# A change to a kernel

A Trainium2 kernel in raw Bass. Each change is traced through the code before it is run; then its result is given, and at the end why.

## The inputs

From the reference program:

~~~python
kernel_name = 'mk_conv_preact_d2_conv_nchw128_3c73a5'
~~~

The reference program's inputs, by name, type and shape:

~~~text
x: float32 [8, 128, 256, 256]
L0_conv_theta_s: float32 [128, 2]
L0_conv_w_dw: float32 [128]
L0_conv_w_pw: float32 [128, 128]
L1_conv_w_c1: float32 [128, 512]
L1_conv_b_c1: float32 [128]
L1_conv_bn1_g: float32 [128]
L1_conv_bn1_b: float32 [128]
L1_conv_dw_w: float32 [128, 1, 3, 3]
L1_conv_dw_b: float32 [128]
L1_conv_gn_g: float32 [128]
L1_conv_gn_b: float32 [128]
L1_conv_pw1_w: float32 [128, 128]
L1_conv_pw1_b: float32 [128]
L1_conv_pw2_w: float32 [128, 128]
L1_conv_pw2_b: float32 [128]
L1_conv_w_c2: float32 [512, 128]
L1_conv_b_c2: float32 [512]
L1_conv_bn2_g: float32 [512]
L1_conv_bn2_b: float32 [512]
~~~

## The kernel

This version passes the check below. Parts that the changes do not touch are left out, as marked.

~~~python
from contextlib import ExitStack
import concourse.bass as bass
from concourse import mybir
F32 = mybir.dt.float32
BF16 = mybir.dt.bfloat16
ALU = mybir.AluOpType
ACT = mybir.ActivationFunctionType
P = 128
B, H, W = 8, 256, 256
HH, HW = H // 2, W // 2
G = 4
BANK = 512
ROWS = 8
CH = ROWS * W
NCH = H // ROWS
SLOTS = 4
NG = NCH // SLOTS
HC = CH // 4
# ... lines 19 to 26 stand in the diff
assert HC == BANK and NCH % SLOTS == 0 and TILE == 2 * BANK
def preact_kernel(nc, x, theta_s, w_dw, w_pwT, w_c1T, b_c1, bn1_g, bn1_b, dw_w, dw_b, gn_g, gn_b,
                  pw1_wT, pw1_b, pw2_wT, pw2_b, w_c2T, b_c2, bn2_g, bn2_b, out):
    x1_dram = nc.dram_tensor("x1_dram", (B * NCH, P, CH), F32, kind="Internal").ap()
    y1_dram = nc.dram_tensor("y1_dram", (B * NT, P, TILE), F32, kind="Internal").ap()
    h2_dram = nc.dram_tensor("h2_dram", (B * NT, P, TILE), F32, kind="Internal").ap()
    with ExitStack() as ctx:
        def sb(name, shape, dt=F32):
            return ctx.enter_context(nc.sbuf_tensor(name, shape, dt))
        def sem(name):
            return ctx.enter_context(nc.semaphore(name))
        ident = sb("ident", [P, P])
        group_mean = sb("group_mean", [P, P])
        all_mean = sb("all_mean", [P, P])
# ... lines 41 to 48 left out
        taps = sb("taps", [P, 9])
        tap_diag = sb("tap_diag", [P, len(PE_TAPS), P])
        bdw = sb("bdw", [P, 1])
        gn = sb("gn", [P, 2])
        pw1T = sb("pw1T", [P, P])
        bpw1 = sb("bpw1", [P, 1])
        pw2T = sb("pw2T", [P, P])
        bpw2 = sb("bpw2", [P, 1])
        c2T = sb("c2T", [P, 4, P])
# ... lines 58 to 68 left out
        scale0, scale0r, q0, bias0 = (small[:, k:k + 1] for k in range(8, 12))
        pad_u = small[:, 12:13]
        q1, bias1, h_scale, h_bias = (small[:, k:k + 1] for k in range(13, 17))
        ln_scale, ln_shift, bias_pw1, h2_mean = (small[:, k:k + 1] for k in range(17, 21))
# ... lines 73 to 78 left out
        w_pw1b = sb("w_pw1b", [P, P])
        stats_x = sb("stats_x", [P, NCH * 4 * 6])
        sums_x1 = sb("sums_x1", [P, 2, NCH])
        stats_y1 = sb("stats_y1", [P, B * NCH * 6])
        stats_o = sb("stats_o", [P, NT * 2 * 6])
        gram = sb("gram", [P, P + 1])
# ... lines 85 to 87 left out
        def cut(n):
            at[0] += n
            assert at[0] <= 38500
            return arena[:, at[0] - n:at[0]]
        ring = cut((SLOTS * ROWS + 2) * W).rearrange("p (r c) -> p r c", c=W)
# ... lines 93 to 98 stand in the diff
        h_pad = cut((HH + 2) * (HW + 2)).rearrange("p (r c) -> p r c", c=HW + 2)
        o_all = cut(HH * HW).rearrange("p (r c) -> p r c", c=HW)
        y1_in = o_in = [cut(TILE) for _ in range(2)]
        a_buf = [cut(BANK) for _ in range(2)]
        h2_buf = [cut(BANK) for _ in range(2)]
        hT_buf = [cut(4 * (P + 1)).rearrange("p (k c) -> p k c", k=4) for _ in range(2)]
        at[0] = (SLOTS * ROWS + 2) * W
        h2_in = [cut(TILE) for _ in range(2)]
        g_buf = [cut(4 * HC).rearrange("p (q n) -> p q n", q=4) for _ in range(2)]
# ... lines 108 to 119 stand in the diff
        vec_ready, vec_done = sem("vec_ready"), sem("vec_done")
        shift_ready, c1_ready = sem("shift_ready"), sem("c1_ready")
# ... lines 122 to 134 stand in the diff
        hT_done, hT_ready = sem("hT_done"), sem("hT_ready")
        gram_done, gram_added = sem("gram_done"), sem("gram_added")
        c2_done, g_ready, s_done = sem("c2_done"), sem("g_ready"), sem("s_done")
        x1_stored = [sem(f"x1_stored{k}") for k in range(2)]
        y1_stored = [sem(f"y1_stored{k}") for k in range(2)]
        h2_stored = [sem(f"h2_stored{k}") for k in range(2)]
        out_stored = [sem(f"out_stored{s}") for s in range(SLOTS)]
        def nth(t, back=0):
            return t + (1 + LEAD - back)
        CONSTS = 7
        PARAMS = [(theta[:, :], theta_s), (wdw[:, :], w_dw), (pwT[:, :], w_pwT), (c1T[:, :, :], w_c1T),
                  (bc1[:, :], b_c1), (bn1[:, 0:1], bn1_g), (bn1[:, 1:2], bn1_b), (taps[:, :], dw_w),
                  (bdw[:, :], dw_b), (gn[:, 0:1], gn_g), (gn[:, 1:2], gn_b), (pw1T[:, :], pw1_wT),
                  (bpw1[:, :], pw1_b), (pw2T[:, :], pw2_wT), (bpw2[:, :], pw2_b), (c2T[:, :, :], w_c2T),
                  (bc2[:, :], b_c2), (bn2[:, 0, :], bn2_g), (bn2[:, 1, :], bn2_b)]
        def wait_alone(eng, value, *sems):
            for s_ in sems:
                eng.wait_ge(s_, value)
            eng.sem_inc(passed, 1)
        block = ctx.enter_context(nc.Block())
        @block.sync
# ... lines 156 to 202 stand in the diff
            def load_output_group(g):
                for s in range(SLOTS):
                    if s % 2 == 0:
                        sp.wait_ge(c2_done, nth(g * SLOTS + s, SLOTS - 1))
                        sp.dma_start(h2_in[s // 2], h2_dram[g * 2 + s // 2]).then_inc(h2_loaded[s // 2], 16)
                    if not isinstance(g, int):
                        sp.wait_ge(out_stored[s], g * 16)
# ... lines 210 to 217 left out
        def _(pool):
# ... lines 219 to 231 left out
            with pool.Fori(0, B) as b:
                with pool.Fori(0, NG) as g:
                    for s in range(SLOTS):
                        pool.wait_ge(out_ready, b * NCH + g * SLOTS + (s + 1))
                        pool.dma_start(out[b, :, bass.ds((g * SLOTS + s) * CH, CH)]
                                       .rearrange("p (r c) -> p r c", c=W), slot(s)).then_inc(out_stored[s], 16)
        @block.scalar
# ... lines 239 to 257 stand in the diff
                    k = s // 2
                    act.wait_ge(c1_done, nth(t))
                    if s % 2 == 0:
                        act.wait_ge(y1_stored[k], b * (16 * NG) + g * 16 + 16)
                        act.wait_ge(y1_counted, nth(t, SLOTS - 1))
                    nc.scalar.activation(y1_out[k][:, (s % 2) * HC:(s % 2 + 1) * HC], ps[:, s, :],
                                         ACT.Identity, bias=bias1).then_inc(y1_ready, 1)
                    if s % 2 == 1:
                        act.wait_ge(y1_ready, nth(t))
# ... lines 267 to 301 stand in the diff
            with act.Fori(0, B * NCH // 2) as i:
                for k in range(2):
                    act.wait_ge(c2_done, nth(i * 2 + k))
                    act.wait_ge(s_done, nth(i * 2 + k, 2))
                    for q in range(4):
                        last = nc.scalar.activation(g_buf[k][:, q, :], ps[:, 4 * k + q, :], ACT.Gelu,
                                                    bias=z_bias[:, q:q + 1], scale=z_scale[:, q:q + 1])
                    last.then_inc(g_ready, 1)
        @block.tensor
        def _(pe):
            mm = nc.tensor.matmul
            for counter in (conv_done, c1_done, dw_done, pw1_done, pw2_done, hT_done, gram_done, c2_done):
                pe.sem_inc(counter, LEAD)
            def channel_means(n, weights):
                pe.wait_ge(mom_ready, n)
                mm(ps_small[:, 0:2], weights[:, :], mom, start=True, stop=True).then_inc(gmom_ready, 1)
            def vector_product(n, weights, vec):
                pe.wait_ge(vec_ready, n)
                mm(ps_small[:, 4:5], weights, vec, start=True, stop=True).then_inc(vec_done, 1)
            def shift_group(b, g):
                for s in range(SLOTS):
# ... lines 323 to 399 stand in the diff
            mm(ps[:, 1, 0:P], h2_mean_row[:, 0, :], h2_mean_row[:, 1, :], start=True, stop=True).then_inc(cov_done, 1)
            pe.wait_ge(cov_ready, 3)
            mm(ps[:, 2, :], gram[:, 0:P], c2T[:, :, :], start=True, stop=True)
            for q in range(4):
                last = mm(ps[:, 3, q:q + 1], c2T[:, q, :], h2_mean, start=True, stop=True)
            last.then_inc(cov_done, 1)
            pe.wait_ge(cov_ready, 4)
            for q in range(4):
                last = mm(ps[:, 4, q:q + 1], cov_w[:, q, :], ones[:, 0:1], start=True, stop=True)
            last.then_inc(cov_done, 1)
            pe.wait_ge(bn2_ready, 1)
            with pe.Fori(0, B * NG) as g:
                for s in range(SLOTS):
# ... lines 413 to 415 left out
                    pe.wait_ge(g_ready, nth(g * SLOTS + s, 2))
                    for q in range(4):
                        last = mm(ps[:, 4 * k + q, :], c2T[:, q, :], h2_in[s // 2][:, k * HC:(k + 1) * HC],
                                  start=True, stop=True)
                    last.then_inc(c2_done, 1)
# ... lines 421 to 427 stand in the diff
                steps[0], steps[1] = base, 0
            def done(ins):
                steps[1] += 1
# ... lines 431 to 472 left out
            tt(c1H[:, 1, :], cov_w[:, 0, :], cov_w[:, 2, :], ALU.subtract)
            tt(c1H[:, 2, :], cov_w[:, 1, :], cov_w[:, 3, :], ALU.add)
            done(tt(c1H[:, 3, :], cov_w[:, 1, :], cov_w[:, 3, :], ALU.subtract))
            done(ts(c1H[:, :, :], c1H[:, :, :], 0.5, None, ALU.mult))
            for n, (dy, dx) in enumerate(PE_TAPS):
                ts(tap_diag[:, n, :], ident[:, :], taps[:, 3 * dy + dx:3 * dy + dx + 1], None, ALU.mult)
            nc.vector.memset(gram[:, :], 0.0).then_inc(setup_done, 1)
# ... lines 480 to 498 stand in the diff
                    op0=ALU.mult, op1=ALU.add).then_inc(u_up, 1)
# ... lines 500 to 532 stand in the diff
                    op0=ALU.mult, op1=ALU.add).then_inc(mom_ready, 1)
                normaliser(b * 2 + 1, b * 2 + 1)
                done(tt(scale0, center_w, rstd, ALU.mult))
                done(tt(scale0r, scale0, right, ALU.mult))
                done(tt(q0, wdw[:, :], rstd, ALU.mult))
                tt(q0, q0, gmom[:, 0:1], ALU.mult).then_inc(vec_ready, 1)
                ts(w_center[:, :], pwT[:, :], scale0, None, ALU.mult)
                ts(w_right[:, :], pwT[:, :], scale0r, None, ALU.mult)
                done(tt(pad_u, gmom[:, 0:1], inv_center_y, ALU.mult))
                for k in range(2):
                    for col in (0, W + 1):
                        ts(u_buf[k][:, :, col], ones[:, 0:ROWS], pad_u, None, ALU.mult)
                done(pad_row(0))
# ... lines 546 to 559 stand in the diff
                ts(mom, mom, 1.0 / (H * W), None, ALU.mult).then_inc(mom_ready, 1)
                normaliser(b * 2 + 2, b * 2 + 2)
                tt(q1, rstd, gmom[:, 0:1], ALU.mult).then_inc(vec_ready, 1)
                done(ts(w_c1b[:, :, :], c1H[:, :, :], rstd, None, ALU.mult))
                dve.wait_ge(vec_done, b * 2 + 2)
                stt(out=bias1, in0=ps_small[:, 4:5], scalar=-2.0, in1=bc1[:, :],
                    op0=ALU.mult, op1=ALU.add).then_inc(c1_ready, 1)
                with dve.Fori(0, NG) as g:
                    for s in range(SLOTS):
                        t = b * NCH + g * SLOTS + s
                        dve.wait_ge(y1_ready, nth(t))
# ... lines 571 to 576 stand in the diff
            done(nc.vector.bn_aggr(mom, stats_y1[:, :]))
            done(ts(tmp, mom[:, 1:2], 1.0, None, ALU.mult))
            root(2 * B + 1)
            done(tt(h_scale, bn1[:, 0:1], rstd, ALU.mult))
            done(tt(tmp, mom[:, 0:1], h_scale, ALU.mult))
            tt(h_bias, bn1[:, 1:2], tmp, ALU.subtract)
            for k in range(2):
                dve.wait_ge(y1_stored[k], 16 * (B * NT // 2) + 16)
            for edge in (0, HH + 1):
                nc.vector.memset(h_pad[:, edge, :], 0.0)
            for edge in (0, HW + 1):
                nc.vector.memset(h_pad[:, 1:HH + 1, edge], 0.0)
            for k in range(2):
                last = nc.vector.memset(hT_buf[k][:, :, P], 1.0)
# ... lines 591 to 626 stand in the diff
                stt(out=mom[:, 1:2], in0=mom[:, 0:1], scalar=mom[:, 0:1], in1=mom[:, 1:2],
                    op0=ALU.mult, op1=ALU.add).then_inc(mom_ready, 1)
                normaliser(b + (2 * B + 1), b + (2 * B + 2))
                done(tt(ln_scale, rstd, gn[:, 0:1], ALU.mult))
                done(stt(out=ln_shift, in0=bdw[:, :], scalar=gmom[:, 0:1], in1=ln_scale,
                         op0=ALU.subtract, op1=ALU.mult))
                tt(ln_shift, ln_shift, gn[:, 1:2], ALU.add).then_inc(vec_ready, 1)
# ... lines 634 to 652 stand in the diff
            dve.wait_ge(gram_added, nth(B * NT, 1))
            ts(h2_mean, gram[:, P:P + 1], 1.0 / count, None, ALU.mult).then_inc(cov_ready, 1)
            dve.wait_ge(cov_done, 1)
            ts(h2_mean_row[:, 0, :], ps[0:1, 0, 0:P], -1.0, None, ALU.mult)
            nc.vector.tensor_copy(h2_mean_row[:, 1, :], ps[0:1, 0, 0:P]).then_inc(cov_ready, 1)
            dve.wait_ge(cov_done, 2)
            stt(out=gram[:, 0:P], in0=gram[:, 0:P], scalar=1.0 / count, in1=ps[:, 1, 0:P],
                op0=ALU.mult, op1=ALU.add).then_inc(cov_ready, 1)
# ... lines 661 to 674 left out
            with dve.Fori(0, B * NG) as g:
                for s in range(SLOTS):
# ... lines 677 to 684 left out
                    cells = slot(s).rearrange("p (r a) c -> p a r c", a=2)
# ... lines 686 to 691 left out
                    for a in range(2):
# ... lines 693 to 695 left out
                        for e in range(2):
                            last = stt(out=pixels[:, e], in0=band, scalar=0.5 - e, in1=pixels[:, e],
# ... lines 698 to 740 left out
~~~

## The check

Each version is built for the chip and then run in the instruction-level simulator with its race detector on. The run must end, and the outputs must be finite and agree with the reference within bounds. A version can fail by a data race, a semaphore race, a deadlock, NaN or inf, wrong values, a read of memory that it has not written, or a refusal by the build. The simulator fills memory that was never written with NaN and refuses most reads of bytes that still belong to an earlier tile. The race detector takes semaphore waits and drains, with what follows from them, as order. Queue order serves between TensorE's matmuls and transposes, except in the row-tile case below; on another engine it does not order a compute instruction's write after an earlier compute instruction's read, whatever the distance. It also counts as data races, when nothing orders them, two engines on one PSUM bank and 32-partition quadrant, reads included; two matmuls from different row tiles of one tiling mode into one bank and quadrant; and two Pool instructions in which different Q7 cores both read or both write the same 16 partitions, the cores being counted from each operand's start partition. A wait on an engine's compute instruction covers its earlier compute instructions. Most reads of SBUF or PSUM bytes last written under another tensor's name are refused, padding included.

## Change 1, to the kernel above

~~~diff
--- before.py
+++ after.py
@@ -19,8 +19,10 @@
 TROWS = 8
 TILE = TROWS * HW
 NT = HH // TROWS
-PE_TAPS = [(0, 0), (0, 1), (0, 2), (1, 0)]
-DVE_TAPS = [(1, 1), (1, 2), (2, 0), (2, 1), (2, 2)]
+PE_TAPS = [(0, 0), (0, 1), (0, 2)]
+DVE_TAPS = [(1, 0), (1, 1), (1, 2), (2, 0), (2, 1), (2, 2)]
+ADDS = len(DVE_TAPS) - 1
+DW_LAG = 2
 EPS = 1e-5
 TINY = 2.0 ** -30
 LEAD = 4
@@ -93,6 +95,7 @@
         u_buf = [cut(ROWS * (W + 2)).rearrange("p (r c) -> p r c", c=W + 2) for _ in range(2)]
         v_buf = [cut(CH) for _ in range(2)]
         x1_buf = [cut(CH) for _ in range(2)]
+        ahead = [cut(CH) for _ in range(SLOTS)]
         squares = cut(CH // 2).bitcast(BF16)
         y1_out = [cut(TILE) for _ in range(2)]
         at[0] = 0
@@ -108,12 +111,15 @@
         s_buf = [cut(4 * HC).rearrange("p (q n) -> p q n", q=4) for _ in range(2)]
         ps = ctx.enter_context(nc.psum_tensor("ps", [P, 8, BANK], F32))
         ps_small = ps[:, 7, :]
+        def banks(k):
+            return ps[:, 4 * k:4 * k + 4, :].rearrange("p a n -> p (a n)")
         def slot(s, above=0, below=0):
             return ring[:, 1 + s * ROWS - above:1 + (s + 1) * ROWS + below, :]
         params_in = sem("params_in")
         passed = sem("passed")
         consts_made = sem("consts_made")
         setup_done = sem("setup_done")
+        primed = sem("primed")
         dve_step = sem("dve_step")
         mom_ready, gmom_ready = sem("mom_ready"), sem("gmom_ready")
         var_ready, std_ready = sem("var_ready"), sem("std_ready")
@@ -122,13 +128,15 @@
         bn1_ready, ln_ready, bn2_ready = sem("bn1_ready"), sem("ln_ready"), sem("bn2_ready")
         cov_ready, cov_done = sem("cov_ready"), sem("cov_done")
         slot_in = [sem(f"slot_in{s}") for s in range(SLOTS)]
-        u_up, u_done, v_done = sem("u_up"), sem("u_done"), sem("v_done")
+        ahead_in = [sem(f"ahead_in{s}") for s in range(SLOTS)]
+        u_up, v_done = sem("u_up"), sem("v_done")
         dw_acc, dw_counted = sem("dw_acc"), sem("dw_counted")
         halves_done, out_ready = sem("halves_done"), sem("out_ready")
         y1_loaded = [sem(f"y1_loaded{k}") for k in range(2)]
         h2_loaded = [sem(f"h2_loaded{k}") for k in range(2)]
         xe_loaded = [sem(f"xe_loaded{s}") for s in range(SLOTS)]
-        x_counted, conv_done, x1_ready, sq_done = sem("x_counted"), sem("conv_done"), sem("x1_ready"), sem("sq_done")
+        x_counted, x_in_psum, u_done = sem("x_counted"), sem("x_in_psum"), sem("u_done")
+        conv_done, x1_ready, sq_done = sem("conv_done"), sem("x1_ready"), sem("sq_done")
         c1_done, y1_ready, y1_counted = sem("c1_done"), sem("y1_ready"), sem("y1_counted")
         h_ready, dw_done, dw_taken = sem("h_ready"), sem("dw_done"), sem("dw_taken")
         pw1_done, a_ready, pw2_done, h2_ready = sem("pw1_done"), sem("a_ready"), sem("pw2_done"), sem("h2_ready")
@@ -156,47 +164,64 @@
         def _(sp):
             for dst, src in PARAMS:
                 sp.dma_start(dst, src).then_inc(params_in, 16)
-            def load_x(b, g, s, above=0, below=0):
+            def load_x_ahead(b, g, s):
+                sp.wait_ge(x_counted, nth(b * NCH + g * SLOTS + s, SLOTS))
+                sp.dma_start(ahead[s], x[b, :, bass.ds((g * SLOTS + s) * CH, CH)]).then_inc(ahead_in[s], 16)
+            def load_ring(b, g, s, first=False, last=False):
+                t = b * NCH + g * SLOTS + s
+                above, below = int(s == 0 and not first), int(s == SLOTS - 1 and not last)
+                wait_alone(sp, nth(t, SLOTS), x_in_psum)
+                sp.wait_ge(u_done, nth(t, SLOTS if s == SLOTS - 1 else SLOTS - 1))
                 sp.dma_start(slot(s, above, below),
                              x[b, :, bass.ds(((g * SLOTS + s) * ROWS - above) * W, (ROWS + above + below) * W)]
                              .rearrange("p (r c) -> p r c", c=W)).then_inc(slot_in[s], 16)
-            def load_shift_group(b, g, first=False, last=False):
-                for s in range(SLOTS):
-                    if first:
-                        sp.wait_ge(x_counted, nth(b * NCH + (NCH - SLOTS + s)))
-                    else:
-                        sp.wait_ge(x1_ready, nth(b * NCH + g * SLOTS + s, SLOTS))
-                    load_x(b, g, s, int(s == 0 and not first), int(s == SLOTS - 1 and not last))
-            with sp.Fori(0, B) as b:
-                wait_alone(sp, nth(b * NCH, 1), c1_done)
+            def load_group(b, g, following, first=False, last=False):
+                for s in range(SLOTS):
+                    load_ring(b, g, s, first, last)
+                    if following and not first:
+                        load_x_ahead(b + 1, g, s)
+                if following and first:
+                    sp.wait_ge(c1_done, nth(b * NCH, 1))
+                    for s in range(SLOTS):
+                        load_x_ahead(b + 1, g, s)
+            def load_image(b, following):
+                load_group(b, 0, following, first=True)
+                with sp.Fori(1, NG - 1) as g:
+                    load_group(b, g, following)
+                load_group(b, NG - 1, following, last=True)
+                wait_alone(sp, nth((b + 1 + int(following)) * NCH, 1), x_counted)
                 with sp.Fori(0, NG) as g:
                     for s in range(SLOTS):
-                        sp.wait_ge(x_counted, nth(b * NCH + g * SLOTS + s, SLOTS))
-                        load_x(b, g, s)
-                load_shift_group(b, 0, first=True)
-                with sp.Fori(1, NG - 1) as g:
-                    load_shift_group(b, g)
-                load_shift_group(b, NG - 1, last=True)
-                sp.wait_ge(x1_ready, nth(b * NCH, 1 - NCH))
-                wait_alone(sp, b * (16 * NCH // 2) + (16 * NCH // 2 + 16), *x1_stored)
-                with sp.Fori(0, NG) as g:
-                    for s in range(SLOTS):
-                        sp.wait_ge(c1_done, nth(b * NCH + g * SLOTS + s, SLOTS))
-                        sp.dma_start(slot(s), x1_dram[b * NCH + g * SLOTS + s]
-                                     .rearrange("p (r c) -> p r c", c=W)).then_inc(slot_in[s], 16)
+                        wait_alone(sp, nth(b * NCH + g * SLOTS + s, SLOTS), c1_done)
+                        sp.wait_ge(x1_stored[s % 2], b * (8 * NCH) + g * (8 * SLOTS) + (s // 2 * 16 + 32))
+                        sp.dma_start(ahead[s], x1_dram[b * NCH + g * SLOTS + s]).then_inc(ahead_in[s], 16)
+            with sp.Fori(0, NG) as g:
+                for s in range(SLOTS):
+                    load_x_ahead(0, g, s)
+            with sp.Fori(0, B - 1) as b:
+                load_image(b, following=True)
+            load_image(B - 1, following=False)
             for k in range(2):
                 sp.wait_ge(y1_stored[k], 16 * (B * NT // 2) + 16)
             sp.wait_ge(bn1_ready, 1)
-            with sp.Fori(0, B) as b:
+            def planes_step(b, i, new, old):
+                for k in range(2):
+                    j = i * 2 + k
+                    if new:
+                        sp.wait_ge(h_ready, nth(b * NT + j, 2))
+                        sp.dma_start(y1_in[k], y1_dram[b * NT + j]).then_inc(y1_loaded[k], 16)
+                    if old:
+                        for half in range(2):
+                            sp.wait_ge(h2_ready, nth((b - 1) * (2 * NT) + j * 2 + half))
+                            sp.dma_start(h2_dram[(b - 1) * NT + j, :, half * BANK:(half + 1) * BANK], h2_buf[half]
+                                         ).then_inc(h2_stored[half], 16)
+            def planes(b, new=True, old=True):
                 with sp.Fori(0, NT // 2) as i:
-                    for k in range(2):
-                        sp.wait_ge(h_ready, nth(b * NT + i * 2 + k, 2))
-                        sp.dma_start(y1_in[k], y1_dram[b * NT + i * 2 + k]).then_inc(y1_loaded[k], 16)
-                with sp.Fori(0, NT) as j:
-                    for k in range(2):
-                        sp.wait_ge(h2_ready, nth(b * (2 * NT) + j * 2 + k))
-                        sp.dma_start(h2_dram[b * NT + j, :, k * BANK:(k + 1) * BANK], h2_buf[k]
-                                     ).then_inc(h2_stored[k], 16)
+                    planes_step(b, i, new, old)
+            planes(0, old=False)
+            with sp.Fori(1, B) as b:
+                planes(b)
+            planes(B, new=False)
             for k in range(2):
                 sp.wait_ge(h2_stored[k], 16 * (B * NT) + 16)
             sp.wait_ge(bn2_ready, 1)
@@ -239,19 +264,39 @@
         def _(act):
             for stored in x1_stored + y1_stored + h2_stored:
                 act.sem_inc(stored, 16)
-            for counter in (sq_done, y1_ready, h_ready, a_ready, hT_ready, g_ready):
+            for counter in (x_in_psum, x1_ready, sq_done, y1_ready, h_ready, a_ready, hT_ready, g_ready):
                 act.sem_inc(counter, LEAD)
             def square_root(n):
                 act.wait_ge(var_ready, n)
                 nc.scalar.activation(std, var, ACT.Sqrt).then_inc(std_ready, 1)
-            def square_group(b, g):
-                for s in range(SLOTS):
-                    i = g * SLOTS + s
-                    act.wait_ge(x1_ready, nth(b * NCH + i))
-                    act.dma_start(x1_dram[b * NCH + i], x1_buf[s % 2]).then_inc(x1_stored[s % 2], 16)
-                    act.wait_ge(sq_done, nth(b * NCH + i, 1))
-                    nc.scalar.activation(squares, x1_buf[s % 2], ACT.Square,
-                                         accum_out=sums_x1[:, 1, bass.ds(i, 1)]).then_inc(sq_done, 1)
+            def put_x(b, g, s):
+                t = b * NCH + g * SLOTS + s
+                k = s % 2
+                act.wait_ge(slot_in[s], b * (16 * NG) + g * 16 + 16)
+                act.wait_ge(x1_ready, nth(t, 2))
+                nc.scalar.activation(banks(k), slot(s).rearrange("p r c -> p (r c)"), ACT.Identity,
+                                     bias=bias0).then_inc(x_in_psum, 1)
+            def take_x1(b, g, s):
+                i = g * SLOTS + s
+                t = b * NCH + i
+                k = s % 2
+                act.wait_ge(conv_done, nth(t))
+                act.wait_ge(x1_stored[k], b * (8 * NCH) + g * (8 * SLOTS) + (s // 2 * 16 + 16))
+                act.wait_ge(sq_done, nth(t, 2))
+                nc.scalar.activation(x1_buf[k], banks(k), ACT.Identity,
+                                     accum_out=sums_x1[:, 0, bass.ds(i, 1)]).then_inc(x1_ready, 1)
+                act.wait_ge(x1_ready, nth(t))
+                act.dma_start(x1_dram[t], x1_buf[k]).then_inc(x1_stored[k], 16)
+                act.wait_ge(sq_done, nth(t, 1))
+                nc.scalar.activation(squares, x1_buf[k], ACT.Square,
+                                     accum_out=sums_x1[:, 1, bass.ds(i, 1)]).then_inc(sq_done, 1)
+            def shift_group(b, g, first=False):
+                for s in range(SLOTS):
+                    put_x(b, g, s)
+                    if s:
+                        take_x1(b, g, s - 1)
+                    elif not first:
+                        take_x1(b, g - 1, SLOTS - 1)
             def y1_group(b, g):
                 for s in range(SLOTS):
                     t = b * NCH + g * SLOTS + s
@@ -267,35 +312,51 @@
                         act.dma_start(y1_dram[b * NT + g * 2 + k], y1_out[k]).then_inc(y1_stored[k], 16)
             with act.Fori(0, B) as b:
                 square_root(b * 2 + 1)
-                with act.Fori(0, NG) as g:
-                    square_group(b, g)
+                act.wait_ge(primed, b + 2)
+                shift_group(b, 0, first=True)
+                with act.Fori(1, NG) as g:
+                    shift_group(b, g)
+                take_x1(b, NG - 1, SLOTS - 1)
                 square_root(b * 2 + 2)
                 act.wait_ge(c1_ready, b + 1)
                 with act.Fori(0, NG) as g:
                     y1_group(b, g)
             square_root(2 * B + 1)
             act.wait_ge(bn1_ready, 1)
-            with act.Fori(0, B) as b:
-                act.wait_ge(h2_ready, nth(b * (2 * NT), 1))
-                with act.Fori(0, NT // 2) as i:
-                    for k in range(2):
-                        act.wait_ge(y1_loaded[k], b * (16 * NT // 2) + i * 16 + 16)
-                        nc.scalar.activation(h_pad[:, bass.ds((i * 2 + k) * TROWS + 1, TROWS), 1:HW + 1],
+            def planes_step(b, i, new, old):
+                for k in range(2):
+                    j = i * 2 + k
+                    n = (b - 1) * (2 * NT) + j * 2
+                    if old:
+                        for half in range(2):
+                            act.wait_ge(pw1_done, nth(n + half))
+                            act.wait_ge(pw2_done, nth(n + half, 2))
+                            nc.scalar.activation(a_buf[half], ps[:, half, :], ACT.Gelu,
+                                                 bias=bias_pw1).then_inc(a_ready, 1)
+                        act.wait_ge(h2_ready, nth(n + 1))
+                    if new:
+                        act.wait_ge(y1_loaded[k], b * (8 * NT) + i * 16 + 16)
+                        nc.scalar.activation(h_pad[:, bass.ds(j * TROWS + 1, TROWS), 1:HW + 1],
                                              y1_in[k].rearrange("p (r c) -> p r c", c=HW), ACT.Gelu,
                                              bias=h_bias, scale=h_scale).then_inc(h_ready, 1)
-                square_root(b + (2 * B + 2))
-                act.wait_ge(ln_ready, b + 1)
-                with act.Fori(0, NT) as j:
-                    n = b * (2 * NT) + j * 2
-                    for k in range(2):
-                        act.wait_ge(pw1_done, nth(n + k))
-                        act.wait_ge(pw2_done, nth(n + k, 2))
-                        nc.scalar.activation(a_buf[k], ps[:, k, :], ACT.Gelu, bias=bias_pw1).then_inc(a_ready, 1)
-                    for k in range(2):
-                        act.wait_ge(hT_done, nth(n + k))
-                        act.wait_ge(gram_done, nth(b * NT + j, 1))
-                        nc.scalar.activation(hT_buf[k][:, :, 0:P], ps[:, 4 + k, :].rearrange("p (k c) -> p k c", k=4),
-                                             ACT.Copy).then_inc(hT_ready, 1)
+                    if old:
+                        for half in range(2):
+                            act.wait_ge(hT_done, nth(n + half))
+                            act.wait_ge(gram_done, nth((b - 1) * NT + j, 1))
+                            nc.scalar.activation(hT_buf[half][:, :, 0:P],
+                                                 ps[:, 4 + half, :].rearrange("p (k c) -> p k c", k=4),
+                                                 ACT.Copy).then_inc(hT_ready, 1)
+            def planes(b, new=True, old=True):
+                if old:
+                    act.wait_ge(ln_ready, b)
+                with act.Fori(0, NT // 2) as i:
+                    planes_step(b, i, new, old)
+                if new:
+                    square_root(b + (2 * B + 2))
+            planes(0, old=False)
+            with act.Fori(1, B) as b:
+                planes(b)
+            planes(B, new=False)
             act.wait_ge(var_ready, 3 * B + 2)
             nc.scalar.activation(z_std[:, :], z_tmp, ACT.Sqrt).then_inc(std_ready, 1)
             act.wait_ge(bn2_ready, 1)
@@ -323,77 +384,118 @@
                     t = b * NCH + g * SLOTS + s
                     k = s % 2
                     pe.wait_ge(v_done, t + 1)
-                    pe.wait_ge(x1_ready, nth(t, 2))
+                    pe.wait_ge(x_in_psum, nth(t))
                     for r in range(4):
                         mm(ps[:, 4 * k + r, :], w_center[:, :], v_buf[k][:, r * BANK:(r + 1) * BANK],
-                           start=True, stop=False)
+                           start=False, stop=False, skip_group_check=True)
                         last = mm(ps[:, 4 * k + r, :], w_right[:, :], u_buf[k][:, 2 * r:2 * r + 2, 2:W + 2],
-                                  start=False, stop=True)
+                                  start=False, stop=True, skip_group_check=True)
                     last.then_inc(conv_done, 1)
-            def c1_group(b, g):
+            def c1_group(b, g, last_image):
                 for s in range(SLOTS):
                     t = b * NCH + g * SLOTS + s
-                    pe.wait_ge(slot_in[s], b * (48 * NG) + g * 16 + (32 * NG + 16))
+                    pe.wait_ge(ahead_in[s], b * (32 * NG) + g * 16 + ((16 if last_image else 32) * NG + 16))
                     pe.wait_ge(y1_ready, nth(t, SLOTS))
-                    cells = slot(s).rearrange("p (r a) (c e) -> p a e r c", a=2, e=2)
+                    cells = ahead[s].rearrange("p (r a c e) -> p a e r c", a=2, c=HW, e=2)
                     for q in range(4):
                         last = mm(ps[:, s, :], w_c1b[:, q, :], cells[:, q // 2, q % 2, :, :],
                                   start=(q == 0), stop=(q == 3))
                     last.then_inc(c1_done, 1)
-            pe.wait_ge(setup_done, 1)
-            with pe.Fori(0, B) as b:
+            def prime(bank):
+                return mm(ps[:, bank, :], ident[:, :], c2T[:, :, :], start=True, stop=True)
+            def image(b, last_image=False):
                 channel_means(b * 2 + 1, group_mean)
                 vector_product(b * 2 + 1, pwT[:, :], q0)
-                wait_alone(pe, b + 1, shift_ready)
-                with pe.Fori(0, NG) as g:
+                pe.wait_ge(shift_ready, b + 1)
+                prime(7).then_inc(primed, 1)
+                pe.wait_ge(primed, b + 2)
+                shift_group(b, 0)
+                with pe.Fori(1, NG) as g:
                     shift_group(b, g)
                 channel_means(b * 2 + 2, group_mean)
                 vector_product(b * 2 + 2, c1T[:, 0, :], q1)
                 wait_alone(pe, b + 1, c1_ready)
                 with pe.Fori(0, NG) as g:
-                    c1_group(b, g)
-            def dw_tile(b, j, last_tile=False):
+                    c1_group(b, g, last_image)
+            pe.wait_ge(setup_done, 1)
+            for bank in range(7):
+                last = prime(bank)
+            last.then_inc(primed, 1)
+            with pe.Fori(0, B - 1) as b:
+                image(b)
+            image(B - 1, last_image=True)
+            def first_conv(b, j, back):
+                n = b * (2 * NT) + j * 2
+                pe.wait_ge(gram_added, nth(b * NT + j, back))
+                for half in range(2):
+                    pe.wait_ge(a_ready, nth(n + half, 2))
+                    mm(ps[:, half, :], w_pw1b[:, :], o_all[:, bass.ds(j * TROWS + 4 * half, 4), :],
+                       start=True, stop=True).then_inc(pw1_done, 1)
+            def second_conv(b, j):
+                n = b * (2 * NT) + j * 2
+                for half in range(2):
+                    pe.wait_ge(a_ready, nth(n + half))
+                    pe.wait_ge(h2_ready, nth(n + half, 2))
+                    mm(ps[:, 2 + half, :], pw2T[:, :], a_buf[half], start=True, stop=True).then_inc(pw2_done, 1)
+            def turn_h2(b, j):
+                n = b * (2 * NT) + j * 2
+                for half in range(2):
+                    pe.wait_ge(h2_ready, nth(n + half))
+                    pe.wait_ge(hT_ready, nth(n + half, 2))
+                    for c in range(4):
+                        last = nc.tensor.transpose(ps[:, 4 + half, c * P:(c + 1) * P],
+                                                   h2_buf[half][:, c * P:(c + 1) * P], ident[:, :])
+                    last.then_inc(hT_done, 1)
+            def gram_tile(b, j):
+                n = b * (2 * NT) + j * 2
+                for half in range(2):
+                    pe.wait_ge(hT_ready, nth(n + half))
+                    for c in range(4):
+                        last = mm(ps[:, 0, 0:P + 1], hT_buf[half][:, c, 0:P], hT_buf[half][:, c, :],
+                                  start=(half == 0 and c == 0), stop=(half == 1 and c == 3))
+                last.then_inc(gram_done, 1)
+            def dw_half(b, j, half, last_tile=False):
                 pe.wait_ge(h_ready, nth(b * NT + j, 0 if last_tile else -1))
-                for k in range(2):
-                    pe.wait_ge(dw_taken, nth(b * (2 * NT) + j * 2 + k, 2))
-                    for n, (dy, dx) in enumerate(PE_TAPS):
-                        last = mm(ps[:, 6 + k, :], tap_diag[:, n, :],
-                                  h_pad[:, bass.ds(j * TROWS + (4 * k + dy), 4), dx:dx + HW],
-                                  start=(n == 0), stop=(n == len(PE_TAPS) - 1))
-                    last.then_inc(dw_done, 1)
+                pe.wait_ge(dw_taken, nth(b * (2 * NT) + j * 2 + half, 2))
+                for n, (dy, dx) in enumerate(PE_TAPS):
+                    last = mm(ps[:, 6 + half, :], tap_diag[:, n, :],
+                              h_pad[:, bass.ds(j * TROWS + (4 * half + dy), 4), dx:dx + HW],
+                              start=(n == 0), stop=(n == len(PE_TAPS) - 1))
+                last.then_inc(dw_done, 1)
+            def planes_step(b, j, new, old):
+                early = isinstance(j, int)
+                if old:
+                    first_conv(b - 1, j, back=1 if early and j == 0 else 2)
+                if new and not early:
+                    dw_half(b, j - DW_LAG, 0)
+                if old:
+                    second_conv(b - 1, j)
+                if new and not early:
+                    dw_half(b, j - DW_LAG, 1)
+                if old and not (early and j == 0):
+                    gram_tile(b - 1, j - 1)
+                if old:
+                    turn_h2(b - 1, j)
+            def planes(b, new=True, old=True):
+                if old:
+                    pe.wait_ge(ln_ready, b)
+                for j in range(DW_LAG):
+                    planes_step(b, j, new, old)
+                with pe.Fori(DW_LAG, NT) as j:
+                    planes_step(b, j, new, old)
+                if old:
+                    gram_tile(b - 1, NT - 1)
+                if new:
+                    for j in range(NT - DW_LAG, NT):
+                        for half in range(2):
+                            dw_half(b, j, half, last_tile=(j == NT - 1))
+                    channel_means(b + (2 * B + 1), all_mean)
+                    vector_product(b + (2 * B + 1), pw1T[:, :], ln_shift)
             pe.wait_ge(bn1_ready, 1)
-            with pe.Fori(0, B) as b:
-                wait_alone(pe, nth(b * NT, 1), gram_added)
-                with pe.Fori(0, NT - 1) as j:
-                    dw_tile(b, j)
-                dw_tile(b, NT - 1, last_tile=True)
-                channel_means(b + (2 * B + 1), all_mean)
-                vector_product(b + (2 * B + 1), pw1T[:, :], ln_shift)
-                wait_alone(pe, b + 1, ln_ready)
-                with pe.Fori(0, NT) as j:
-                    n = b * (2 * NT) + j * 2
-                    for k in range(2):
-                        pe.wait_ge(a_ready, nth(n + k, 2))
-                        mm(ps[:, k, :], w_pw1b[:, :], o_all[:, bass.ds(j * TROWS + 4 * k, 4), :],
-                           start=True, stop=True).then_inc(pw1_done, 1)
-                    for k in range(2):
-                        pe.wait_ge(a_ready, nth(n + k))
-                        pe.wait_ge(h2_ready, nth(n + k, 2))
-                        mm(ps[:, 2 + k, :], pw2T[:, :], a_buf[k], start=True, stop=True).then_inc(pw2_done, 1)
-                    for k in range(2):
-                        pe.wait_ge(h2_ready, nth(n + k))
-                        pe.wait_ge(hT_ready, nth(n + k, 2))
-                        for c in range(4):
-                            last = nc.tensor.transpose(ps[:, 4 + k, c * P:(c + 1) * P],
-                                                       h2_buf[k][:, c * P:(c + 1) * P], ident[:, :])
-                        last.then_inc(hT_done, 1)
-                    pe.wait_ge(gram_added, nth(b * NT + j, 1))
-                    for k in range(2):
-                        pe.wait_ge(hT_ready, nth(n + k))
-                        for c in range(4):
-                            last = mm(ps[:, 6, 0:P + 1], hT_buf[k][:, c, 0:P], hT_buf[k][:, c, :],
-                                      start=(k == 0 and c == 0), stop=(k == 1 and c == 3))
-                    last.then_inc(gram_done, 1)
+            planes(0, old=False)
+            with pe.Fori(1, B) as b:
+                planes(b)
+            planes(B, new=False)
             pe.wait_ge(cov_ready, 1)
             mm(ps[0:1, 0, 0:P], h2_mean, ident[:, :], start=True, stop=True).then_inc(cov_done, 1)
             pe.wait_ge(cov_ready, 2)
@@ -421,7 +523,7 @@
         @block.vector
         def _(dve):
             stt, ts, tt = nc.vector.scalar_tensor_tensor, nc.vector.tensor_scalar, nc.vector.tensor_tensor
-            for counter in (x_counted, x1_ready, y1_counted, dw_taken, h2_ready, gram_added, s_done):
+            for counter in (x_counted, u_done, y1_counted, dw_taken, h2_ready, gram_added, s_done):
                 dve.sem_inc(counter, LEAD)
             steps = [0, 0]
             def start_steps(base):
@@ -480,19 +582,18 @@
             dve.wait_ge(setup_done, 1)
             SETUP_STEPS = 23
             assert steps[1] == SETUP_STEPS
-            def count_x_group(b, g):
-                for s in range(SLOTS):
-                    dve.wait_ge(slot_in[s], b * (48 * NG) + g * 16 + 16)
-                    rows = slot(s).rearrange("p r c -> p (r c)")
-                    for r in range(4):
-                        last = nc.vector.bn_stats(stats_x[:, bass.ds((g * SLOTS + s) * 24 + 6 * r, 6)],
-                                                  rows[:, r * BANK:(r + 1) * BANK])
-                    last.then_inc(x_counted, 1)
-            def shift_rows(b, g, s, last_group=False):
+            def count_x(b, g, s):
+                seen = g * 16 + 16 if isinstance(b, int) else (b - 1) * (32 * NG) + g * 16 + (16 * NG + 16)
+                dve.wait_ge(ahead_in[s], seen)
+                for r in range(4):
+                    last = nc.vector.bn_stats(stats_x[:, bass.ds((g * SLOTS + s) * 24 + 6 * r, 6)],
+                                              ahead[s][:, r * BANK:(r + 1) * BANK])
+                last.then_inc(x_counted, 1)
+            def shift_rows(b, g, s):
                 t = b * NCH + g * SLOTS + s
                 k = s % 2
                 for near in range(s, min(s + 2, SLOTS)):
-                    dve.wait_ge(slot_in[near], b * (48 * NG) + g * 16 + (16 * NG + 16))
+                    dve.wait_ge(slot_in[near], b * (16 * NG) + g * 16 + 16)
                 dve.wait_ge(conv_done, nth(t, 2))
                 u = u_buf[k][:, :, 1:W + 1]
                 stt(out=u, in0=ring[:, s * ROWS:(s + 1) * ROWS, :], scalar=up, in1=slot(s),
@@ -500,33 +601,19 @@
                 dve.wait_ge(u_up, t + 1)
                 stt(out=u, in0=ring[:, s * ROWS + 2:(s + 1) * ROWS + 2, :], scalar=down, in1=u,
                     op0=ALU.mult, op1=ALU.add).then_inc(u_done, 1)
-                dve.wait_ge(u_done, t + 1)
+                dve.wait_ge(u_done, nth(t))
                 stt(out=v_buf[k].rearrange("p (r c) -> p r c", c=W), in0=u_buf[k][:, :, 0:W], scalar=left, in1=u,
                     op0=ALU.mult, op1=ALU.add).then_inc(v_done, 1)
-            def make_x1(b, g, s):
-                i = g * SLOTS + s
-                t = b * NCH + i
-                k = s % 2
-                dve.wait_ge(conv_done, nth(t))
-                dve.wait_ge(x1_stored[k], b * (8 * NCH) + g * (8 * SLOTS) + (s // 2 * 16 + 16))
-                dve.wait_ge(sq_done, nth(t, 2))
-                stt(out=x1_buf[k], in0=ps[:, 4 * k:4 * k + 4, :].rearrange("p a n -> p (a n)"), scalar=bias0,
-                    in1=slot(s).rearrange("p r c -> p (r c)"), op0=ALU.add, op1=ALU.add,
-                    accum_out=sums_x1[:, 0, bass.ds(i, 1)]).then_inc(x1_ready, 1)
-            def shift_group(b, g, first=False):
+            def shift_group(b, g, following):
                 for s in range(SLOTS):
                     shift_rows(b, g, s)
-                    if s:
-                        make_x1(b, g, s - 1)
-                    elif not first:
-                        make_x1(b, g - 1, SLOTS - 1)
+                    if following:
+                        count_x(b + 1, g, s)
             def pad_row(row):
                 return ts(ring[:, row, :], ones[:, :], gmom[:, 0:1], None, ALU.mult)
             IMAGE_STEPS = 26
-            with dve.Fori(0, B) as b:
+            def image(b, following=True):
                 start_steps(b * IMAGE_STEPS + SETUP_STEPS)
-                with dve.Fori(0, NG) as g:
-                    count_x_group(b, g)
                 wait_alone(dve, nth(b * NCH, 1 - NCH), x_counted)
                 done(nc.vector.bn_aggr(mom, stats_x[:, :]))
                 stt(out=mom[:, 1:2], in0=mom[:, 0:1], scalar=mom[:, 0:1], in1=mom[:, 1:2],
@@ -546,14 +633,11 @@
                 dve.wait_ge(vec_done, b * 2 + 1)
                 done(ts(bias0, ps_small[:, 4:5], -1.0, None, ALU.mult))
                 ts(tmp, bias0, 1.0, None, ALU.mult).then_inc(shift_ready, 1)
-                dve.wait_ge(shift_ready, b + 1)
-                shift_group(b, 0, first=True)
-                with dve.Fori(1, NG - 1) as g:
-                    shift_group(b, g)
-                dve.wait_ge(v_done, b * NCH + (NCH - SLOTS))
+                wait_alone(dve, b + 1, shift_ready)
+                with dve.Fori(0, NG - 1) as g:
+                    shift_group(b, g, following)
                 done(pad_row(SLOTS * ROWS + 1))
-                shift_group(b, NG - 1)
-                make_x1(b, NG - 1, SLOTS - 1)
+                shift_group(b, NG - 1, following)
                 dve.wait_ge(x1_ready, nth(b * NCH, 1 - NCH))
                 dve.wait_ge(sq_done, nth(b * NCH, 1 - NCH))
                 done(nc.vector.tensor_reduce(mom, sums_x1[:, :, :], mybir.AxisListType.X, ALU.add))
@@ -571,6 +655,12 @@
                         nc.vector.bn_stats(stats_y1[:, bass.ds(t * 6, 6)],
                                            y1_out[s // 2][:, (s % 2) * HC:(s % 2 + 1) * HC]
                                            ).then_inc(y1_counted, 1)
+            with dve.Fori(0, NG) as g:
+                for s in range(SLOTS):
+                    count_x(0, g, s)
+            with dve.Fori(0, B - 1) as b:
+                image(b)
+            image(B - 1, following=False)
             assert steps[1] == IMAGE_STEPS
             start_steps(B * IMAGE_STEPS + SETUP_STEPS)
             dve.wait_ge(y1_counted, nth(B * NCH, 1))
@@ -591,36 +681,62 @@
             last.then_inc(bn1_ready, 1)
             dve.wait_ge(bn1_ready, 1)
             MIDDLE = B * IMAGE_STEPS + SETUP_STEPS + steps[1]
-            def dw_tile(b, j, last_tile=False):
-                n = b * (2 * NT) + j * 2
-                chain = b * (NT * 8) + j * 8
+            def dw_half(b, j, half, last_tile=False):
+                n = b * (2 * NT) + j * 2 + half
+                chain = b * (NT * 2 * ADDS) + j * (2 * ADDS) + half * ADDS
                 dve.wait_ge(h_ready, nth(b * NT + j, 0 if last_tile else -1))
+                o = o_all[:, bass.ds(j * TROWS + 4 * half, 4), :]
                 for i, (dy, dx) in enumerate(DVE_TAPS):
-                    for k in range(2):
-                        o = o_all[:, bass.ds(j * TROWS + 4 * k, 4), :]
-                        h = h_pad[:, bass.ds(j * TROWS + (4 * k + dy), 4), dx:dx + HW]
-                        w = taps[:, 3 * dy + dx:3 * dy + dx + 1]
-                        if i == 0:
-                            dve.wait_ge(dw_done, nth(n + k))
-                            stt(out=o, in0=h, scalar=w, in1=ps[:, 6 + k, :].rearrange("p (r c) -> p r c", c=HW),
-                                op0=ALU.mult, op1=ALU.add).then_inc(dw_taken, 1)
-                            continue
-                        if i == 1:
-                            dve.wait_ge(dw_taken, nth(n + k))
-                        else:
-                            dve.wait_ge(dw_acc, chain + (2 * (i - 2) + k + 1))
+                    h = h_pad[:, bass.ds(j * TROWS + (4 * half + dy), 4), dx:dx + HW]
+                    w = taps[:, 3 * dy + dx:3 * dy + dx + 1]
+                    if i == 0:
+                        dve.wait_ge(dw_done, nth(n))
+                        stt(out=o, in0=h, scalar=w, in1=ps[:, 6 + half, :].rearrange("p (r c) -> p r c", c=HW),
+                            op0=ALU.mult, op1=ALU.add).then_inc(dw_taken, 1)
+                        dve.wait_ge(dw_taken, nth(n))
+                    else:
                         stt(out=o, in0=h, scalar=w, in1=o, op0=ALU.mult, op1=ALU.add).then_inc(dw_acc, 1)
-                for k in range(2):
-                    dve.wait_ge(dw_acc, chain + (6 + k + 1))
-                    nc.vector.bn_stats(stats_o[:, bass.ds(j * 12 + 6 * k, 6)],
-                                       o_all[:, bass.ds(j * TROWS + 4 * k, 4), :].rearrange("p r c -> p (r c)")
-                                       ).then_inc(dw_counted, 1)
+                        dve.wait_ge(dw_acc, chain + i)
+                nc.vector.bn_stats(stats_o[:, bass.ds(j * 12 + 6 * half, 6)],
+                                   o.rearrange("p r c -> p (r c)")).then_inc(dw_counted, 1)
+            def make_h2(b, j):
+                for half in range(2):
+                    n = b * (2 * NT) + j * 2 + half
+                    dve.wait_ge(pw2_done, nth(n))
+                    dve.wait_ge(h2_stored[half], b * (16 * NT) + j * 16 + 16)
+                    dve.wait_ge(hT_done, nth(n, 2))
+                    stt(out=h2_buf[half].rearrange("p (r c) -> p r c", c=HW),
+                        in0=ps[:, 2 + half, :].rearrange("p (r c) -> p r c", c=HW), scalar=bpw2[:, :],
+                        in1=h_pad[:, bass.ds(j * TROWS + (4 * half + 1), 4), 1:HW + 1],
+                        op0=ALU.add, op1=ALU.add).then_inc(h2_ready, 1)
+            def add_gram(b, j):
+                dve.wait_ge(gram_done, nth(b * NT + j))
+                dve.wait_ge(gram_added, nth(b * NT + j, 1))
+                tt(gram[:, :], gram[:, :], ps[:, 0, 0:P + 1], ALU.add).then_inc(gram_added, 1)
+            def planes_step(b, j, new, old):
+                early = isinstance(j, int)
+                if new and not early:
+                    dw_half(b, j - DW_LAG, 0)
+                if old:
+                    make_h2(b - 1, j)
+                if old and not (early and j == 0):
+                    add_gram(b - 1, j - 1)
+                if new and not early:
+                    dw_half(b, j - DW_LAG, 1)
             PLANE_STEPS = 13
-            with dve.Fori(0, B) as b:
+            def planes(b, new=True, old=True):
+                for j in range(DW_LAG):
+                    planes_step(b, j, new, old)
+                with dve.Fori(DW_LAG, NT) as j:
+                    planes_step(b, j, new, old)
+                if old:
+                    add_gram(b - 1, NT - 1)
+                if not new:
+                    return
+                for j in range(NT - DW_LAG, NT):
+                    for half in range(2):
+                        dw_half(b, j, half, last_tile=(j == NT - 1))
                 start_steps(b * PLANE_STEPS + MIDDLE)
-                with dve.Fori(0, NT - 1) as j:
-                    dw_tile(b, j)
-                dw_tile(b, NT - 1, last_tile=True)
                 wait_alone(dve, b * (2 * NT) + 2 * NT, dw_counted)
                 done(nc.vector.bn_aggr(mom, stats_o[:, :]))
                 done(tt(mom[:, 0:1], mom[:, 0:1], bdw[:, :], ALU.add))
@@ -634,19 +750,10 @@
                 done(ts(w_pw1b[:, :], pw1T[:, :], ln_scale, None, ALU.mult))
                 dve.wait_ge(vec_done, b + (2 * B + 1))
                 tt(bias_pw1, ps_small[:, 4:5], bpw1[:, :], ALU.add).then_inc(ln_ready, 1)
-                with dve.Fori(0, NT) as j:
-                    n = b * (2 * NT) + j * 2
-                    for k in range(2):
-                        dve.wait_ge(pw2_done, nth(n + k))
-                        dve.wait_ge(h2_stored[k], b * (16 * NT) + j * 16 + 16)
-                        dve.wait_ge(hT_done, nth(n + k, 2))
-                        stt(out=h2_buf[k].rearrange("p (r c) -> p r c", c=HW),
-                            in0=ps[:, 2 + k, :].rearrange("p (r c) -> p r c", c=HW), scalar=bpw2[:, :],
-                            in1=h_pad[:, bass.ds(j * TROWS + (4 * k + 1), 4), 1:HW + 1],
-                            op0=ALU.add, op1=ALU.add).then_inc(h2_ready, 1)
-                    dve.wait_ge(gram_done, nth(b * NT + j))
-                    dve.wait_ge(gram_added, nth(b * NT + j, 1))
-                    tt(gram[:, :], gram[:, :], ps[:, 6, 0:P + 1], ALU.add).then_inc(gram_added, 1)
+            planes(0, old=False)
+            with dve.Fori(1, B) as b:
+                planes(b)
+            planes(B, new=False)
             assert steps[1] == PLANE_STEPS
             start_steps(MIDDLE + B * PLANE_STEPS)
             count = float(B * HH * HW)
~~~

### Trace

1. The hunks in order.
- Constants: tap (1,0) moves to VectorE; `ADDS` = 5, `DW_LAG` = 2.
- Arena: four `ahead` buffers of 2048 words. New helper `banks(k)`; semaphores `primed`, `ahead_in`, `x_in_psum`; `u_done` now starts at `LEAD`.
- SP: `ahead` takes the next image's x, later x1; the ring is loaded once per image; y1 loads and h2 stores are interleaved.
- ScalarE: `put_x` writes x + `bias0` into `banks(k)`; `take_x1` evacuates; the planes of images b and b-1 are interleaved.
- TensorE: shift matmuls use `start=False`; `prime` added; c1 reads `ahead`; gram moves from bank 6 to bank 0.
- VectorE: `count_x` reads `ahead`; `make_x1` removed; the `v_done` wait before the bottom `pad_row` removed; planes interleaved.

2. Space. Ring 34·256 = 8704, `u_buf` 2·2064 = 4128, `v_buf` 4096, `x1_buf` 4096, `ahead` 8192, `squares` 1024, `y1_out` 2048: 32288 words, under `assert at[0] <= 38500`. Everything is cut from `arena`, one name.

3. Does the seeded accumulation add? The Trainium skill, PSUM — Partial Sum Buffer, states that ScalarE writes leave the written bits alone, and that a matmul without the first flag adds only where the bit is set. `prime(bank)` writes 4·128 = 512 columns on 128 partitions of banks 0 to 6. `prime(7)` follows `channel_means` and `vector_product`, which clear bank 7's bits. c1 groups on banks 0 to 3 start and write the whole bank, so the bits stay set for the next image. ScalarE waits `primed >= b + 2`: 1 from setup plus one per image. `prime(7)` waits `shift_ready`, raised after VectorE's read of `ps_small[:, 4:5]`. The seed is added to.

4. Banks in the shift loop, with nth(t, back) = t + 5 − back. `put_x(t)` waits `x1_ready >= t+3`, the evacuation of t−2 in the same banks. TensorE waits `x_in_psum >= t+5`; `take_x1` waits `conv_done >= t+5`. At t = 32 the earlier y1 reads of banks 0 to 3: `primed` comes from TensorE, whose c1 waits cover only `y1_ready` of t−4, so chunks 28 to 31 need another route. VectorE waited `y1_ready` for every chunk before image 1's `shift_ready`, then `prime(7)`, then `primed`. That chain orders them.

5. `ahead_in` counts, NG = 8. Loads per slot: 8 for x(0), then per image 8 for x(b+1) and 8 for x1(b); the last image has x1 only. `count_x(b+1)`: b·256 + g·16 + 144; for b = 0, g = 0 that is the ninth load. c1(0): 256 + 16 = 272, the seventeenth. Last image: 7·256 + 128 + 16 = 1936 = 121 loads; before it come 8 + 7·16 = 120. All match. Overwrites: x loads wait `x_counted` of t−4; the first group waits `c1_done >= b·32+4`; x1 loads wait `x_counted` of the whole next image and `c1_done` of t−4. x1 load t = 0 waits `x1_stored[0] >= 32`, the 16 preset plus one store.

6. Ring reloads. `load_ring` waits `x_in_psum` of t−4 and `u_done` of t−3 (t−4 for s = 3). Slot s is read by `shift_rows` of t−5, t−4, t−3, so this covers VectorE. Halo row 0 is read only by s = 0, row 33 only by s = 3. `slot_in` is b·128 + g·16 + 16 on both readers.

7. The removed `dve.wait_ge(v_done, b * NCH + (NCH - SLOTS))`. `pad_row(33)` writes ring row 33 after group g = 6. Is the last read ordered? Row 33 is read by `ring[:, s * ROWS + 2:(s + 1) * ROWS + 2, :]`, rows 26 to 33 at s = 3, t = 27, the instruction that raises `u_done`. The next line is `dve.wait_ge(u_done, nth(t))` = 32, met by exactly that instruction (4 + 28). So the read completes before `pad_row`. The DMA write of row 33 at g = 6 was awaited through `slot_in[3]`, and group 7 has `below` = 0. The v instruction does not touch the ring. `pad_row(0)` of the next image follows all `u_done` waits, and its slot-0 load has `above` = 0. The g = 1 load overwriting row 0 waits `u_done` of t = 1. The suspicion closes.

8. `bias0` is rewritten at image b+1 after VectorE's wait on `x1_ready` for all 32 chunks, covering every `put_x`. `stats_x` is rewritten by `count_x(b+1)` after `done(bn_aggr)`. `sums_x1` is rewritten after `primed`, which follows VectorE's reduce.

9. Bank 0 in the planes. TensorE order per step j: `first_conv(j)`, dw half 0, `second_conv(j)`, dw half 1, `gram_tile(j-1)`, `turn_h2(j)`. `gram_tile(j-1)` writes bank 0 after `second_conv` waited `a_ready` for both halves of j, so ScalarE's read is over. `first_conv(j)` waits `gram_added >= nth(bNT+j, 2)`, the addition of j−2, which is the gram written in step j−1. At j = 0 `back=1` covers the trailing gram of the previous image; at j = 1 no gram was written in step 0. The trailing `gram_tile(NT-1)` directly follows `gram_tile(NT-2)` and `turn_h2(NT-1)` with no `first_conv` between. Is `add_gram(NT-2)` done?

10. Following that. `gram_tile(b-1, 15)` waits only `hT_ready` for tile 15, halves 0 and 1. `hT_ready` comes from ScalarE's copy, which waits `hT_done(n+half)` and `gram_done` of tile 14. `hT_done` follows `turn_h2(15)`, which waits `h2_ready` of tile 15. VectorE's order in step 15 is dw half 0, `make_h2(b-1, 15)`, `add_gram(b-1, 14)`, dw half 1. So `h2_ready` of tile 15 is raised before `add_gram(14)` is issued and does not cover it. Other ScalarE waits in step 15: `pw1_done`, `pw2_done`, `h2_ready(n+1)`, `y1_loaded`, none after `add_gram(14)`. TensorE's `dw_taken` wait in step 15 half 1 is for tile 12 half 1, from step 14. Its last `gram_added` wait, in `first_conv(15)`, covers tile 13. The old loop's `pe.wait_ge(gram_added, nth(b * NT + j, 1))` before the gram is gone. Hence `mm(ps[:, 0, 0:P + 1], ...)` of tile 15 and `tt(gram, gram, ps[:, 0, 0:P + 1])` of tile 14 have no order: a write against a read in bank 0, first met at the end of `planes(1)`.

11. Remaining places. `h_pad` tile j is rewritten after `h2_ready(n+1)`; the dw readers of the old image finished before `ln_ready`. `o_all` tile j−2 is written after `dw_done`, which follows `first_conv(j)` on TensorE. `dw_acc` counts 5 per half, matching `chain + i`. `gram_done` of j−1 is awaited by ScalarE in step j and issued before `turn_h2(j)`, so no cycle forms. The `hT_done(n−2)` wait in `make_h2` refers to the previous step. Whether the builder accepts `skip_group_check` is not printed; the Trainium skill does not say.

12. Weighing. The first phase closes at each place traced, and no count mismatch or wait cycle appears. The missing order in step 10 exists on every schedule, in the first image that has an old plane. The forecast is a data race on PSUM bank 0 between the trailing gram matmul and the addition of the previous gram.

Verdict before the run: it fails with a data race (chance of passing: 6 in 100).

### Result

The version failed with a data race.

~~~text
PsumBankConflict: PSUM bank conflict (core 0): PE WRITE(ps) and the earlier DVE READ(ps) both use PSUM bank 0, partitions 0-31, and nothing orders them: the earlier instruction is DVE instruction #2895 and engine PE is only synchronized with DVE instructions through #2894.
Prior Instruction I-3986 : DVE TensorTensor wait:S[gram_added]>=R[DVE_tmp_3983] out=[dt.float32@gram_set:[[129, 128], [1, 129]]] in=[dt.float32@gram_set:[[129, 128], [1, 129]], dt.float32@ps_set:[[4096, 128], [1, 129]]] op=AluOpType.add  update:S[gram_added]++1
Current Instruction I-2298 :  PE Matmult wait:S[hT_ready]>=R[PE_tmp_2295] out=[dt.float32@ps_set:[[4096, 128], [1, 129]]] in=[dt.float32@arena_set+37380:[[38500, 128], [1, 129]], dt.float32@arena_set+37380:[[38500, 128], [1, 128]]] start_tensor_calc=True stop_tensor_calc=False tile_size=(128, 128) tile_position=(0, 0) 
~~~

## Trying a fix

Step 10 of the trace found this fault. PE Matmult I-2298 is the trailing gram matmul with `start_tensor_calc=True`; DVE instruction #2895, I-3986, is the preceding tile's `tt` on bank 0, while PE is synchronized only through #2894. The `gram_added` wait is missing before that call.

~~~diff
--- before.py
+++ after.py
@@ -485,4 +485,5 @@
                     planes_step(b, j, new, old)
                 if old:
+                    pe.wait_ge(gram_added, nth((b - 1) * NT + (NT - 1), 1))
                     gram_tile(b - 1, NT - 1)
                 if new:
~~~

For the first image the wait asks for 15 + 4 = 19, the preset 4 plus the additions of tiles 0 to 14, so tile 14 is read before bank 0 is overwritten. No cycle forms: that addition needs only `gram_done` of tile 14, raised before `turn_h2(15)`. Inside the loop `first_conv` already supplies this order. The remaining risk is a later fault, in the covariance or output phase, that this race hid. Chance of passing: 87 in 100.

The patched version passed the check.

The pass confirms that the trailing gram was the place; the patched version was not run on a chip. "needs only `gram_done` of tile 14" is false: `add_gram` also waits `gram_added`, and it stands behind `make_h2` of tile 15 in VectorE's queue. Those waits are met before the trailing gram too. The patch cures the fault and gives up only the racing overlap.

## Why change 1 failed

The rule is in the check's text and in the Trainium skill, PSUM — Partial Sum Buffer: two engines on one bank and quadrant at once raise a collision error, and a colliding reader mostly gets wrong data. In the kernel before the change, `pe.wait_ge(gram_added, nth(b * NT + j, 1))` stood before each gram; the change moved the wait into `first_conv`, where it covers the grams inside the loop, and left the trailing gram without one. A chip is exposed whenever VectorE lags (not run).

The trace in hindsight. Step 10 decided it, with the pair, the bank and the dropped wait. One claim in step 6 is false: "Slot s is read by `shift_rows` of t−5, t−4, t−3". Before the load for chunk t, the old rows are read by t−4, by t−5 if s > 0 and by t−3 if s < 3; across groups the halo rows 0 and 33 serve. The closing there still holds. The run settles step 11's doubt: the builder accepts `skip_group_check`. Step 3 took `c2T` as 4·128 columns from the printed `[P, 4, P]`; the patched version's pass agrees with that seeding in the simulator only.

To carry over. When a loop is skewed so that a producer lags by one tile and its wait for the PSUM bank's last reader moves into a neighbouring stage, check the peeled calls before and after the loop. There that stage may be missing between two writes to the bank.
